# A change to a kernel

A Trainium2 kernel in raw Bass. Each change is traced through the code before it is run; then its result is given, and at the end why.

## The inputs

From the reference program:

~~~python
kernel_name = 'mk_perceiver_d1_seqx_r8_3b9205'
~~~

The reference program's inputs, by name, type and shape:

~~~text
x: float32 [32, 64, 512]
ctx_4096: float32 [32, 128, 512]
L0_xattn_Wq_d: float32 [512, 64]
L0_xattn_W_qk: float32 [64, 512]
L0_xattn_Wkv_d: float32 [512, 32]
L0_xattn_Wv_u: float32 [32, 512]
L0_attn_Wqkv: float32 [512, 384]
L0_attn_bqkv: float32 [384]
L0_attn_Wo: float32 [128, 512]
L0_attn_bo: float32 [512]
L0_ffn_weight: float32 [512, 512]
L0_ffn_hadamard: float32 [512, 512]
~~~

## The kernel

This version passes the check below. Parts that the changes do not touch are left out, as marked.

~~~python
from contextlib import ExitStack
import numpy as np
import concourse.bass as bass
from concourse import mybir
F32 = mybir.dt.float32
BF16 = mybir.dt.bfloat16
ALU = mybir.AluOpType
ACT = mybir.ActivationFunctionType
AX = mybir.AxisListType
P = 128
B, SQ, SKV, E = 32, 64, 128, 512
PAIRS = B // 2
EC = E // P
NH, LAT = 16, 32
LQ = E // 8
D2 = E // 4
EPS = 1e-5
ROUND = 1.5 * 2.0 ** 23
QMAX, QMIN, FLOOR = 7.0, -8.0, 1e-5
LOOP = (2, 6)
def perceiver_kernel(nc, x_rows, x_cols, ctx_cols, wq_d, w_qk, wkv_d, wv_u, wqkv, bqkv, wo, bo, weight, hadamard, out):
    with ExitStack() as ctx:
        def sb(name, shape, dt=F32):
            return ctx.enter_context(nc.sbuf_tensor(name, shape, dt))
        def sem(name):
            return ctx.enter_context(nc.semaphore(name))
# ... lines 27 to 34 left out
        bo_row = sb("bo_row", [P, E])
        bv_wide = sb("bv_wide", [P, P])
        const_row = sb("const_row", [P, E])
# ... lines 38 to 42 left out
        tern_t = sb("tern_t", [P, EC, E], BF16)
# ... lines 44 to 49 left out
        ident = sb("ident", [P, P])
# ... lines 51 to 57 left out
        xr = sb("xr", [P, 2, E])
        stat1 = sb("stat1", [P, 6])
        mv1 = sb("mv1", [P, 2])
        aux1 = sb("aux1", [P, 1])
        qk_scale = sb("qk_scale", [P, 1])
        lat = sb("lat", [P, P + 2 * SKV])
        q_t = sb("q_t", [P, 2, 2, EC, SQ])
        ckv = sb("ckv", [P, 2, 2 * SKV])
# ... lines 66 to 69 left out
        prob_t = sb("prob_t", [P, 4, EC, P])
# ... lines 71 to 85 left out
        mx2 = sb("mx2", [P, 1])
        nmx2 = sb("nmx2", [P, 1])
        p2 = sb("p2", [P, P])
        sum2 = sb("sum2", [P, 1])
        rsum2 = sb("rsum2", [P, 1])
        p2t = sb("p2t", [P, P])
# ... lines 92 to 108 left out
        ps = ctx.enter_context(nc.psum_tensor("ps", [P, 8, 512], F32))
        B1, B2, B3, B4 = 4, 5, 6, 7
        def alone(i):
            return isinstance(i, int) and i <= 0
        def query_bank(i):
            return B2 if isinstance(i, int) and i == 0 else 0
        qit_bank = ps[:, B4, :].bitcast(BF16)[:, 0:E]
        ld_w = {k: sem("ld_" + k) for k in ("wq", "wkv", "wqk", "wv", "wqkv", "b", "wo", "w", "had")}
        ld_xt = [sem(f"ld_xt{i}") for i in range(2)]
        ld_ct = [sem(f"ld_ct{i}") for i in range(2)]
        ld_xr = [sem(f"ld_xr{i}") for i in range(2)]
# ... lines 120 to 128 left out
        made = {k: sem("made_" + k) for k in (
            "lat", "qt", "ckv", "ckvk", "s", "pt", "u", "xo", "x2t", "qk", "v", "s2", "p2t", "o2t", "wo", "x3t", "had", "qit", "int")}
        read = {k: sem("read_" + k) for k in (
            "lat", "qt", "ckv", "ckvk", "pt", "u", "xo", "x2t", "qk", "v", "p2t", "o2t", "wo", "x3t", "had", "qit", "int")}
        done = {k: sem("done_" + k) for k in (
            "stat1", "mv1", "aux1", "qk_scale", "mx", "nmx", "exp", "sum", "rsum", "xm", "stat2", "mv2", "aux2", "rstd2",
            "x2n", "x2b", "mx2", "nmx2", "exp2", "rsum2", "stat3", "mv3", "aux3", "rstd3", "floor3", "amax", "step", "qinv",
            "qi", "qscale", "res")}
        def after(eng, s, pair, per=1):
            if isinstance(pair, int) and pair < 0:
                return
            eng.wait_ge(s, (pair + 1) * per)
        def pipeline(body):
            def at(i):
                body(i, i // 2, i % 2, 0 <= i + 1 < PAIRS, 0 <= i < PAIRS, 0 <= i - 1 < PAIRS, 0 <= i - 2 < PAIRS)
            for i in range(-1, 2 * LOOP[0]):
                at(i)
            return at
        def looped(eng, body):
            at = pipeline(body)
            with eng.Fori(*LOOP) as j:
                body(j * 2, j, 0, True, True, True, True)
                body(j * 2 + 1, j, 1, True, True, True, True)
            for i in range(2 * LOOP[1], PAIRS + 2):
                at(i)
        block = ctx.enter_context(nc.Block())
        @block.sync
        def _(sp):
            def load_queries(pair, par):
                sp.dma_start(xt[:, par], x_cols[bass.ds(pair, 1)].rearrange("o p c t -> (o p) c t")).then_inc(ld_xt[par], 16)
            def load_context(pair, par):
                sp.dma_start(ct[:, par], ctx_cols[bass.ds(pair, 1)].rearrange("o p c t -> (o p) c t")).then_inc(ld_ct[par], 16)
            def load_rows(pair, par):
                after(sp, read["xo"], pair - 2)
                sp.dma_start(xr[:, par], x_rows[bass.ds(pair, 1)].rearrange("o p e -> (o p) e")).then_inc(ld_xr[par], 16)
            def store(pair, par):
                after(sp, done["res"], pair)
                sp.dma_start(out[bass.ds(pair, 1)].rearrange("o p e -> (o p) e"), res[:, par]).then_inc(res_free[par], 16)
            sp.dma_start(wq_raw[:], wq_d.rearrange("(c p) n -> p c n", p=P)).then_inc(ld_w["wq"], 16)
            sp.dma_start(wkv_s[:], wkv_d.rearrange("(c p) n -> p c n", p=P)).then_inc(ld_w["wkv"], 16)
            load_queries(0, 0)
            load_context(0, 0)
            for r in range(2):
                sp.dma_start(wqk2[64 * r:64 * r + 64, :], w_qk).then_inc(ld_w["wqk"], 16)
            load_rows(0, 0)
            load_queries(1, 1)
            load_context(1, 1)
            for s in range(3):
                sp.dma_start(b_qkv[:, s:s + 1], bqkv.rearrange("(s p o) -> s p o", p=P, o=1)[s]).then_inc(ld_w["b"], 16)
            sp.dma_start(bo_row[:], bo.rearrange("(o n) -> o n", o=1).to_broadcast([P, E])).then_inc(ld_w["b"], 16)
            sp.dma_start(w_rows[:], weight.rearrange("(c p) n -> p c n", p=P)).then_inc(ld_w["w"], 16)
            sp.dma_start(wo_s[:], wo).then_inc(ld_w["wo"], 16)
            sp.wait_ge(zero_wv, 1)
            for r in range(4):
                sp.dma_start(wv_bd[32 * r:32 * r + 32, :, 32 * r:32 * r + 32],
                             wv_u.rearrange("l (c r d) -> l c r d", c=EC, r=4)[:, :, r, :]).then_inc(ld_w["wv"], 16)
            load_rows(1, 1)
            sp.dma_start(had_s[:], hadamard.rearrange("(c p) n -> p c n", p=P)).then_inc(ld_w["had"], 16)
            sp.dma_start(wqkv_s[:], wqkv.rearrange("(c p) n -> p c n", p=P)).then_inc(ld_w["wqkv"], 16)
            sp.wait_ge(made["lat"], 1)
            load_queries(2, 0)
            load_context(2, 0)
            def body(i, k, par, front, cross, self_, quant):
                pre = isinstance(i, int)
                if not pre or 3 <= i < PAIRS + 3:
                    store(i - 3, 1 - par)
                if not pre or 0 <= i < PAIRS - 3:
                    after(sp, made["lat"], i + 1)
                    if pre and i == 0:
                        load_queries(i + 3, 1)
                    elif par == 1:
                        load_queries(i + 3, 0)
                        if not pre or i + 4 < PAIRS:
                            load_queries(i + 4, 1)
                    load_context(i + 3, 1 - par)
                if not pre or 1 <= i < PAIRS - 1:
                    load_rows(i + 1, 1 - par)
            looped(sp, body)
            for h in range(2):
                sp.wait_ge(half_res, h + 1)
                cols = slice(h * E // 2, (h + 1) * E // 2)
                sp.dma_start(out[PAIRS - 1][:, cols], res[:, (PAIRS - 1) % 2, cols]).then_inc(last_stored, 16)
            sp.wait_ge(last_stored, 32)
            for par in range(2):
                sp.wait_ge(res_free[par], 16 * (1 + PAIRS // 2 - par))
        @block.gpsimd
        def _(pool):
            nc.gpsimd.memset(mean_w[:], 1.0 / E).then_inc(consts_set, 1)
            nc.gpsimd.memset(power[:], -0.5).then_inc(consts_set, 1)
            nc.gpsimd.memset(ident[:], 0.0).then_inc(ident_set, 1)
            nc.gpsimd.memset(ident_b[:], 0.0).then_inc(ident_set, 1)
            nc.gpsimd.memset(p2[:], 0.0).then_inc(consts_set, 1)
            pool.wait_ge(ident_set, 2)
            for m in (ident, ident_b):
                nc.gpsimd.affine_select(out=m[:], in_=m[:], compare_op=ALU.not_equal, fill=1.0, base=0,
                                        pattern=[[-1, P]], channel_multiplier=1).then_inc(ident_set, 1)
            nc.gpsimd.memset(wv_bd[:], 0.0).then_inc(zero_wv, 1)
            pool.wait_ge(consts_set, 3)
            for par in range(2):
                nc.gpsimd.memset(res[:, par, 0:1], 0.0).then_inc(res_free[par], 16)
            def hadamard_centred():
                pool.wait_ge(hmean_read, 1)
                for c in range(EC):
                    nc.gpsimd.tensor_tensor(had_s[:, c], had_s[:, c], had_mean[:], ALU.subtract).then_inc(had_ready, 1)
            def body(i, k, par, front, cross, self_, quant):
                if self_:
                    after(pool, done["aux2"], i - 1)
                    after(pool, done["x2n"], i - 2)
                    after(pool, made["x2t"], i - 2)
                    nc.gpsimd.tensor_tensor(rstd2[:], aux2[:, 0:1], power[:], ALU.pow).then_inc(done["rstd2"], 1)
                    pool.wait_ge(consts_set, 3)
                    after(pool, done["rstd2"], i - 1)
                    nc.gpsimd.tensor_scalar(x2n[:], x2[:], aux2[:, 1:2], rstd2[:], ALU.add, ALU.mult)\
                        .then_inc(done["x2n"], 1)
                if quant:
                    after(pool, done["aux3"], i - 2)
                    after(pool, done["step"], i - 3)
                    nc.gpsimd.tensor_tensor(rstd3[:], aux3[:], power[:], ALU.pow).then_inc(done["rstd3"], 1)
                    pool.wait_ge(consts_set, 3)
                    after(pool, done["rstd3"], i - 2)
                    nc.gpsimd.tensor_scalar(floor3[:], aux3[:], rstd3[:], FLOOR, ALU.mult, ALU.mult)\
                        .then_inc(done["floor3"], 1)
                if self_:
                    if isinstance(i, int) and i == 1:
                        pool.wait_ge(const_ready, 1)
                    after(pool, read["wo"], i - 2)
                    nc.gpsimd.tensor_tensor(x2b[:], x2[:], const_row[:], ALU.add).then_inc(done["x2b"], 1)
                if isinstance(i, int) and i == 1:
                    hadamard_centred()
                if front:
                    after(pool, done["aux1"], i + 1)
                    nc.gpsimd.tensor_tensor(qk_scale[:], aux1[:], power[:], ALU.pow).then_inc(done["qk_scale"], 1)
                if quant and not (isinstance(i, int) and i == PAIRS + 1):
                    after(pool, read["int"], i - 2)
                    pool.wait_ge(res_free[par], k * 16)
                    nc.gpsimd.tensor_tensor(res[:, par], prod[:], x3[:, par], ALU.add).then_inc(done["res"], 1)
            looped(pool, body)
        @block.scalar
        def _(act):
            def copy(dst, src):
                return nc.scalar.activation(dst, src, ACT.Copy)
            def body(i, k, par, front, cross, self_, quant):
                def exps(h0, h1):
                    for h in range(h0, h1):
                        last = nc.scalar.activation(prob[:, h, :], ps[:, h // 4, (h % 4) * P:(h % 4) * P + P], ACT.Exp,
                                                    bias=nmx[:, h:h + 1], scale=qk_scale[:])
                    return last
                def q_copy(slot, bank):
                    copy(q_t[:, slot], ps[:, bank, :].rearrange("p (c b q) -> p b c q", c=EC, b=2)).then_inc(read["qt"], 1)
                def pt_copy(r):
                    after(act, made["pt"], i * 4 + r)
                    copy(prob_t[:, r, :, :], ps[:, r, :].rearrange("p (c t) -> p c t", c=EC)).then_inc(read["pt"], 1)
                if cross:
                    after(act, done["nmx"], i * 2)
                    exps(0, 6)
                if quant:
                    after(act, made["x3t"], i - 2)
                    after(act, made["had"], i - 3)
                    copy(x3t[:], ps[:, B3, :].rearrange("p (c t) -> p c t", c=EC)).then_inc(read["x3t"], 1)
                if cross:
                    exps(6, 8).then_inc(done["exp"], 1)
                if front:
                    after(act, made["lat"], i + 1)
                    cols = slice(0 if alone(i) or par == 1 else P, P + 2 * SKV)
                    copy(lat[:, cols], ps[:, B2, cols]).then_inc(read["lat"], 1)
                if cross:
                    after(act, done["nmx"], i * 2 + 1)
                    exps(8, 11)
                if self_:
                    after(act, made["x2t"], i - 1)
                    copy(x2t[:], ps[:, B2, :].rearrange("p (c t) -> p c t", c=EC)).then_inc(read["x2t"], 1)
                if cross:
                    exps(11, 16).then_inc(done["exp"], 1)
                    if isinstance(i, int) and i == 1:
                        act.wait_ge(hmean_made, 1)
                        copy(had_mean[:], ps[:, B4, :]).then_inc(hmean_read, 1)
                    pt_copy(0)
                    pt_copy(1)
                if self_:
                    after(act, made["qk"], i - 1)
                    if isinstance(i, int) and i == 1:
                        act.wait_ge(ld_w["b"], 64)
                    nc.scalar.activation(q2[:], ps[:, B1, 0:P], ACT.Identity, bias=b_qkv[:, 0:1])
                    nc.scalar.activation(k2[:], ps[:, B1, P:2 * P], ACT.Identity, bias=b_qkv[:, 1:2])\
                        .then_inc(read["qk"], 1)
                    after(act, made["v"], i - 1)
                    copy(v2[:], ps[:, B2, 0:P]).then_inc(read["v"], 1)
                if front and par == 1 and not alone(i):
                    act.wait_ge(made["qt"], k + 3)
                    q_copy(0, 0)
                if cross:
                    pt_copy(2)
                    pt_copy(3)
                if front and alone(i):
                    after(act, made["qt"], i + 1)
                    q_copy(1 - par, query_bank(i))
                elif front and par == 1:
                    q_copy(1, 1)
                if self_:
                    after(act, done["nmx2"], i - 1)
                    after(act, done["rsum2"], i - 2)
                    for bb in range(2):
                        h = slice(64 * bb, 64 * bb + 64)
                        nc.scalar.activation(p2[h, h], ps[h, B3, 0:SQ], ACT.Exp, bias=nmx2[h, :], scale=float(D2) ** -0.5,
                                             accum_out=sum2[h, :]).then_inc(done["exp2"], 1)
                if front:
                    after(act, made["ckv"], i + 1)
                    copy(ckv[:, 1 - par], ps[:, B1, 0:2 * SKV]).then_inc(read["ckv"], 1)
                if self_:
                    after(act, made["p2t"], i - 1)
                    copy(p2t[:], ps[:, B3, 0:P]).then_inc(read["p2t"], 1)
                if isinstance(i, int) and i == 1:
                    act.wait_ge(row_made, 1)
                    copy(scale_row[:], ps[:, B4, :]).then_inc(row_read, 1)
                if cross:
                    after(act, made["u"], i)
                    after(act, made["xo"], i - 1)
                    copy(u_t[:], ps[:, B2, :].rearrange("p (c t) -> p c t", c=EC)).then_inc(read["u"], 1)
                if isinstance(i, int) and i == 0:
                    for half, bank in ((0, B4), (1, B3)):
                        act.wait_ge(ternt_made, half + 1)
                        copy(tern_t[:, 2 * half:2 * half + 2, :],
                             ps[:, bank, :].bitcast(BF16).rearrange("p (c o) -> p c o", c=2)).then_inc(ternt_read, 1)
                if self_:
                    after(act, made["o2t"], i - 1)
                    after(act, made["wo"], i - 2)
                    copy(o2t[:], ps[:, B3, 0:P]).then_inc(read["o2t"], 1)
                if front:
                    after(act, made["ckvk"], i + 1)
                    copy(ckv_k[:], ps[:, B1, 0:2 * P].rearrange("p (b l) -> p b l", b=2)[:, :, 0:LAT])\
                        .then_inc(read["ckvk"], 1)
            looped(act, body)
        @block.vector
        def _(dve):
            V = nc.vector
            dve.wait_ge(mean_made, 1)
            dve.wait_ge(ld_w["wq"], 16)
            V.tensor_tensor(wq_c[:], wq_raw[:], ps[:, B4, 0:LQ].unsqueeze(1).to_broadcast([P, EC, LQ]),
                            ALU.subtract).then_inc(wq_ready, 1)
            dve.wait_ge(ident_set, 4)
            V.tensor_reduce(fold[:], ident[:].rearrange("p (r l) -> p l r", r=4), AX.X, ALU.add).then_inc(fold_made, 1)
            dve.wait_ge(fold_made, 1)
            V.tensor_copy(fold4[:], fold[:].unsqueeze(1).to_broadcast([P, 4, LAT])).then_inc(fold_made, 1)
            def ternary():
                dve.wait_ge(ld_w["w"], 16)
                V.tensor_reduce(w_abs[:], w_rows[:], AX.X, ALU.add, apply_absolute_value=True).then_inc(wabs_done, 1)
                dve.wait_ge(wabs_done, 1)
                V.tensor_scalar(w_scale[:], w_abs[:], 1.0 / E, FLOOR, ALU.mult, ALU.max).then_inc(wscale_done, 1)
                dve.wait_ge(wscale_done, 1)
                V.tensor_scalar(w_half[:], w_scale[:], 0.5, None, ALU.mult)
                V.tensor_scalar(w_nhalf[:], w_scale[:], -0.5, None, ALU.mult).then_inc(whalf_done, 1)
                V.tensor_copy(w_wide[:], w_scale[:].unsqueeze(2).to_broadcast([P, EC, P])).then_inc(wide_done, 1)
                dve.wait_ge(whalf_done, 1)
                for c in range(EC):
                    if c:
                        dve.wait_ge(tern_done, c)
                    V.tensor_scalar(w_neg[:], w_rows[:, c, :], w_nhalf[:, c:c + 1], None, ALU.is_lt).then_inc(neg_done, 1)
                    dve.wait_ge(neg_done, c + 1)
                    V.scalar_tensor_tensor(tern[:, c, :], w_rows[:, c, :], w_half[:, c:c + 1], w_neg[:], ALU.is_gt,
                                           ALU.subtract).then_inc(tern_done, 1)
            def body(i, k, par, front, cross, self_, quant):
                def largest(pair, half):
                    h = slice(8 * half, 8 * half + 8)
                    V.tensor_reduce(mx[:, h], ps[:, 2 * half:2 * half + 2, :].rearrange("p r (c k) -> p (r c) k", c=EC),
                                    AX.X, ALU.max).then_inc(done["mx"], 1)
                    after(dve, done["qk_scale"], pair)
                    dve.wait_ge(done["mx"], pair * 2 + 1 + half)
                    V.tensor_scalar(nmx[:, h], mx[:, h], qk_scale[:], -1.0, ALU.mult, ALU.mult).then_inc(done["nmx"], 1)
                def sums(half):
                    h = slice(8 * half, 8 * half + 8)
                    dve.wait_ge(done["exp"], i * 2 + 1 + half)
                    V.tensor_reduce(sum_a[:, h], prob[:, h, :], AX.X, ALU.add).then_inc(done["sum"], 1)
                if self_:
                    after(dve, made["xo"], i - 1)
                    after(dve, done["rsum"], i - 1)
                    V.tensor_tensor(xm[:], ps[:, B1, :].rearrange("p (h d) -> p h d", h=NH),
# ... lines 405 to 411 left out
                    after(dve, read["xo"], i - 1)
                    V.bn_stats(stat2[:], x2[:]).then_inc(done["stat2"], 1)
                    dve.wait_ge(ld_w["wq"], 16)
                    after(dve, done["stat2"], i - 1)
                    V.bn_aggr(mv2[:], stat2[:]).then_inc(done["mv2"], 1)
                    after(dve, done["mv2"], i - 1)
                    V.tensor_scalar(aux2[:, 1:2], mv2[:, 0:1], -1.0, None, ALU.mult)
                    V.tensor_scalar(aux2[:, 0:1], mv2[:, 1:2], EPS, None, ALU.add).then_inc(done["aux2"], 1)
                if cross:
                    largest(i, 1)
                if isinstance(i, int) and i == 0:
                    dve.wait_ge(ld_w["b"], 64)
                    V.tensor_copy(bv_wide[:], b_qkv[:, 2:3].to_broadcast([P, P])).then_inc(bvw_done, 1)
                    ternary()
                    dve.wait_ge(cb_made, 1)
                    V.tensor_tensor(const_row[:], ps[:, B4, :], bo_row[:], ALU.add).then_inc(const_ready, 1)
                if quant:
                    after(dve, read["wo"], i - 2)
                    V.bn_stats(stat3[:], x3[:, par]).then_inc(done["stat3"], 1)
                    dve.wait_ge(ld_w["wq"], 16)
                    after(dve, done["stat3"], i - 2)
                    V.bn_aggr(mv3[:], stat3[:]).then_inc(done["mv3"], 1)
                    after(dve, done["mv3"], i - 2)
                    after(dve, done["floor3"], i - 3)
                    V.tensor_scalar(aux3[:], mv3[:, 1:2], EPS, None, ALU.add).then_inc(done["aux3"], 1)
                    after(dve, made["had"], i - 2)
                    V.tensor_reduce(amax[:], ps[:, B4, :], AX.X, ALU.max, apply_absolute_value=True)\
# ... lines 439 to 446 left out
                    after(dve, done["qinv"], i - 2)
                    V.tensor_scalar(z[:], ps[:, B4, :], qinv[:], ROUND, ALU.mult, ALU.add).then_inc(read["had"], 1)
                    after(dve, read["had"], i - 2)
                    V.tensor_scalar(qi[:], z[:], ROUND, QMAX, ALU.subtract, ALU.min).then_inc(done["qi"], 1)
                if cross:
                    after(dve, done["rsum"], i - 1)
                    sums(0)
                    sums(1)
                if self_:
                    after(dve, made["s2"], i - 1)
                    V.tensor_reduce(mx2[:], ps[:, B3, 0:SQ], AX.X, ALU.max).then_inc(done["mx2"], 1)
                    after(dve, done["mx2"], i - 1)
                    V.tensor_scalar(nmx2[:], mx2[:], -float(D2) ** -0.5, None, ALU.mult).then_inc(done["nmx2"], 1)
                if quant:
                    after(dve, made["qit"], i - 2)
                    V.tensor_scalar(qi_t[:], qit_bank.rearrange("p (c t) -> p c t", c=EC), QMIN, None, ALU.max)\
                        .then_inc(read["qit"], 1)
                if front:
                    dve.wait_ge(ld_xr[1 - par], (k + par + 1) * 16)
                    after(dve, made["lat"], i + 1)
                    V.bn_stats(stat1[:], xr[:, 1 - par]).then_inc(done["stat1"], 1)
                    dve.wait_ge(ld_w["wq"], 16)
                    after(dve, done["stat1"], i + 1)
                    V.bn_aggr(mv1[:], stat1[:]).then_inc(done["mv1"], 1)
                    after(dve, done["mv1"], i + 1)
                    after(dve, done["qk_scale"], i)
                    V.tensor_scalar(aux1[:], mv1[:, 1:2], EPS, float(LAT), ALU.add, ALU.mult).then_inc(done["aux1"], 1)
                if cross:
                    after(dve, done["sum"], i, 2)
                    after(dve, done["xm"], i - 1)
# ... lines 477 to 481 left out
                if quant:
                    after(dve, read["int"], i - 3)
                    V.tensor_scalar(qscale[:], step_raw[:], rstd3[:], None, ALU.mult).then_inc(done["qscale"], 1)
                if front:
                    after(dve, made["s"], i + 1)
                    largest(i + 1, 0)
                if quant:
# ... lines 489 to 492 left out
                    if isinstance(i, int) and i == 2:
                        dve.wait_ge(row_read, 1)
                    if isinstance(i, int) and i == PAIRS + 1:
                        for h in range(2):
# ... lines 497 to 499 left out
                            V.scalar_tensor_tensor(prod[:, cols], ps[:, B4 - h, 0:E // 2], qscale[:], scale_row[:, cols],
                                                   ALU.mult, ALU.mult).then_inc(half_prod, 1)
                            dve.wait_ge(half_prod, h + 1)
                            V.tensor_tensor(res[:, par, cols], prod[:, cols], x3[:, par, cols], ALU.add)\
                                .then_inc(half_res, 1)
                    else:
                        V.scalar_tensor_tensor(prod[:], ps[:, B4, :], qscale[:], scale_row[:], ALU.mult, ALU.mult)\
                            .then_inc(read["int"], 1)
                if self_:
                    after(dve, made["wo"], i - 1)
# ... lines 510 to 516 left out
        def _(pe):
            def keep_busy(count, bank):
                for _ in range(count):
                    pe.matmul(ps[:, bank, 0:P], mean_w[:], mean_w[:], start=True, stop=True)
            pe.wait_ge(consts_set, 3)
            keep_busy(4, 0)
            pe.wait_ge(ld_w["wq"], 16)
            for c in range(EC):
                mm = pe.matmul(ps[:, B4, 0:LQ], mean_w[:], wq_raw[:, c, :], start=(c == 0), stop=(c == EC - 1))
# ... lines 526 to 529 left out
            def wide_bias():
                pe.wait_ge(bvw_done, 1)
                pe.wait_ge(ld_w["wo"], 16)
                pe.matmul(ps[:, B4, :], bv_wide[:], wo_s[:], start=True, stop=True).then_inc(cb_made, 1)
            def wide_scale():
                pe.wait_ge(wide_done, 1)
                pe.wait_ge(hmean_read, 1)
                for o in range(EC):
                    mm = pe.matmul(ps[:, B4, o * P:(o + 1) * P], w_wide[:, o, :], ident[:], start=True, stop=True)
                mm.then_inc(row_made, 1)
            def hadamard_mean():
                pe.wait_ge(ld_w["had"], 16)
                pe.wait_ge(ternt_read, 1)
                for c in range(EC):
                    mm = pe.matmul(ps[:, B4, :], mean_w[:], had_s[:, c, :], start=(c == 0), stop=(c == EC - 1))
                mm.then_inc(hmean_made, 1)
            def ternary_transposed(half, bank):
                pe.wait_ge(tern_done, EC)
                if half == 0:
                    pe.wait_ge(const_ready, 1)
                for c in range(2):
                    for o in range(EC):
                        col = (EC * c + o) * P
                        mm = pe.transpose(ps[:, bank, :].bitcast(BF16)[:, col:col + P],
                                          tern[:, o, (2 * half + c) * P:(2 * half + c + 1) * P], ident_b[:])
                mm.then_inc(ternt_made, 1)
            def body(i, k, par, front, cross, self_, quant):
                first = isinstance(i, int)
                def transposed(r):
                    if r % 2 == 0:
                        pe.wait_ge(done["exp"], i * 2 + r // 2 + 1)
                    for c in range(EC):
                        mm = pe.transpose(ps[:, r, c * P:(c + 1) * P], prob[:, 4 * r + c, :], ident[:])
                    mm.then_inc(made["pt"], 1)
                if self_:
                    after(pe, read["u"], i - 1)
                    if cross:
                        after(pe, read["ckvk"], i)
                    if first and i == 1:
                        pe.wait_ge(ld_w["wv"], 64)
                    for c in range(EC):
                        mm = pe.matmul(ps[:, B1, c * P:(c + 1) * P], u_t[:, c, :], wv_bd[:, c, :], start=True, stop=True)
# ... lines 572 to 591 left out
                            pe.matmul(ps[64 * t:64 * t + 64, B2, 0:P], wq_c[:, c, :], xt[:, t, c, :],
                                      start=(c == 0), stop=(c == EC - 1))
                if front:
                    pe.wait_ge(ld_ct[1 - par], (k + par + 1) * 16)
                    if first and i == -1:
                        pe.wait_ge(ld_w["wkv"], 16)
                    for c in range(EC):
                        mm = pe.matmul(ps[32 * c:32 * c + 32, B2, P:P + 2 * SKV], wkv_s[:, c, :], ct[:, 1 - par, c, :],
                                       start=True, stop=True)
                    mm.then_inc(made["lat"], 1)
                if first and i == 1:
                    hadamard_mean()
                if quant:
                    if first and i >= PAIRS:
                        keep_busy(2, 0)
                    after(pe, read["x3t"], i - 2)
                    after(pe, read["int"], i - 3)
                    if first and i == 2:
                        pe.wait_ge(row_read, 1)
                        pe.wait_ge(had_ready, EC)
                    for c in range(EC):
                        mm = pe.matmul(ps[:, B4, :], x3t[:, c, :], had_s[:, c, :], start=(c == 0), stop=(c == EC - 1))
                    mm.then_inc(made["had"], 1)
                if self_:
# ... lines 616 to 620 left out
                    mm.then_inc(made["x2t"], 1)
                def projected():
                    if first and i == -1:
                        pe.wait_ge(ld_w["wqk"], 32)
                        pe.wait_ge(fold_made, 2)
                    if alone(i):
                        for c in range(EC):
                            mm = pe.matmul(ps[:, query_bank(i), c * P:(c + 1) * P], wqk2[:, c * P:(c + 1) * P], lat[:, 0:P],
                                           start=True, stop=True)
                        mm.then_inc(made["qt"], 1)
                    pe.matmul(ps[:, B1, 0:2 * SKV], fold4[:].rearrange("p r l -> p (r l)"), lat[:, P:P + 2 * SKV],
                              start=True, stop=True).then_inc(made["ckv"], 1)
                if cross:
                    if first and i == 0:
                        keep_busy(10, B3)
                    transposed(0)
                    transposed(1)
                if first and i == 0:
                    after(pe, read["lat"], i + 1)
                    projected()
                    wide_bias()
                if self_:
                    if first and i == PAIRS:
                        keep_busy(2, 0)
                    after(pe, read["x2t"], i - 1)
                    if first and i == 1:
                        pe.wait_ge(ld_w["wqkv"], 16)
                    for s in range(2):
                        for c in range(EC):
# ... lines 650 to 656 left out
                if front and par == 1 and not alone(i):
                    pe.wait_ge(read["pt"], i * 4 + 2)
                    for c in range(EC):
                        for t in range(2):
                            g = slice(64 * t, 64 * t + 64)
                            mm = pe.matmul(ps[:, t, c * P:(c + 1) * P], wqk2[g, c * P:(c + 1) * P], lat[g, 0:P],
                                           start=True, stop=True)
                    mm.then_inc(made["qt"], 1)
                if cross:
                    transposed(2)
# ... lines 667 to 671 left out
                if self_:
                    if first and i == PAIRS:
                        keep_busy(2, 0)
                    after(pe, read["qk"], i - 1)
                    if first and i == 1:
                        pe.wait_ge(ternt_read, 2)
                    for bb in range(2):
                        h = slice(64 * bb, 64 * bb + 64)
                        mm = pe.matmul(ps[h, B3, 0:SQ], q2[:, h], k2[:, h], start=True, stop=True)
                    mm.then_inc(made["s2"], 1)
                    if first and i == PAIRS:
                        keep_busy(5, 0)
# ... lines 684 to 694 left out
                    projected()
                    if first and i == -1:
                        keep_busy(2, B3)
                if cross:
                    pe.wait_ge(read["pt"], i * 4 + 4)
                    after(pe, read["ckvk"], i)
                    if first and i == 0:
                        pe.wait_ge(read["qt"], 2)
                    if self_:
                        after(pe, read["v"], i - 1)
# ... lines 705 to 708 left out
                                           ckv_k[:, bb, :],
                                           prob_t[:, r, :, 64 * bb:64 * bb + 64], start=True, stop=True)
                    mm.then_inc(made["u"], 1)
                if self_:
                    after(pe, done["exp2"], i - 1, 2)
                    pe.transpose(ps[:, B3, 0:P], p2[:], ident[:]).then_inc(made["p2t"], 1)
                if front:
                    if alone(i):
                        after(pe, read["qt"], i + 1)
                    elif par == 1:
                        pe.wait_ge(read["qt"], 2 * k + 4)
                    after(pe, read["ckv"], i + 1)
                    if cross:
                        pe.wait_ge(read["pt"], i * 4 + 4)
                    for c in range(EC):
                        for r in range(4):
                            g = slice(32 * r, 32 * r + 32)
                            for bb in range(2):
                                mm = pe.matmul(ps[64 * bb:64 * bb + 64, r, c * P:(c + 1) * P], q_t[g, 1 - par, bb, c, :],
                                               ckv[g, 1 - par, bb * SKV:(bb + 1) * SKV], start=True, stop=True)
                    mm.then_inc(made["s"], 1)
                if self_:
                    after(pe, read["p2t"], i - 1)
                    after(pe, read["v"], i - 1)
                    pe.matmul(ps[:, B3, 0:P], v2[:], p2t[:], start=True, stop=True).then_inc(made["o2t"], 1)
                if front:
                    for bb in range(2):
                        mm = pe.transpose(ps[:, B1, bb * P:(bb + 1) * P], ckv[:, 1 - par, bb * SKV:(bb + 1) * SKV], ident[:])
                    mm.then_inc(made["ckvk"], 1)
                if quant:
# ... lines 739 to 747 left out
                    else:
                        for c in range(EC):
                            mm = pe.matmul(ps[:, B4, :], qi_t[:, c, :], tern_t[:, c, :], start=(c == 0), stop=(c == EC - 1))
                        mm.then_inc(made["int"], 1)
                if first and i == 0:
                    ternary_transposed(0, B4)
                    ternary_transposed(1, B3)
                if self_:
                    if first and i == PAIRS:
                        keep_busy(1, 0)
                    after(pe, read["o2t"], i - 1)
                    pe.matmul(ps[:, B3, :], o2t[:], wo_s[:], start=True, stop=True).then_inc(made["wo"], 1)
            looped(pe, body)
def kernel(x, ctx_4096, L0_xattn_Wq_d, L0_xattn_W_qk, L0_xattn_Wkv_d, L0_xattn_Wv_u, L0_attn_Wqkv, L0_attn_bqkv,
# ... lines 762 to 775 left out
    for name, a in named:
        a = np.ascontiguousarray(a)
        arrays[name] = a
        args.append(nc.dram_tensor(name, a.shape, mybir.dt.from_np(a.dtype), kind="ExternalInput").ap())
    args.append(nc.dram_tensor("y", (PAIRS, P, E), F32, kind="ExternalOutput").ap())
# ... lines 781 to 784 left out
~~~

## The check

Each version is built for the chip and then run in the instruction-level simulator with its race detector on. The run must end, and the outputs must be finite and agree with the reference within bounds. A version can fail by a data race, a semaphore race, a deadlock, NaN or inf, wrong values, a read of memory that it has not written, or a refusal by the build. The simulator fills memory that was never written with NaN and refuses most reads of bytes that still belong to an earlier tile.

## Change 1, to the kernel above

~~~diff
--- before.py
+++ after.py
@@ -278,6 +278,12 @@
                 def pt_copy(r):
                     after(act, made["pt"], i * 4 + r)
                     copy(prob_t[:, r, :, :], ps[:, r, :].rearrange("p (c t) -> p c t", c=EC)).then_inc(read["pt"], 1)
+                def latents():
+                    after(act, made["lat"], i + 1)
+                    cols = slice(0 if alone(i) or par == 1 else P, P + 2 * SKV)
+                    copy(lat[:, cols], ps[:, B2, cols]).then_inc(read["lat"], 1)
+                if isinstance(i, int) and i == 0:
+                    latents()
                 if cross:
                     after(act, done["nmx"], i * 2)
                     exps(0, 6)
@@ -287,10 +293,8 @@
                     copy(x3t[:], ps[:, B3, :].rearrange("p (c t) -> p c t", c=EC)).then_inc(read["x3t"], 1)
                 if cross:
                     exps(6, 8).then_inc(done["exp"], 1)
-                if front:
-                    after(act, made["lat"], i + 1)
-                    cols = slice(0 if alone(i) or par == 1 else P, P + 2 * SKV)
-                    copy(lat[:, cols], ps[:, B2, cols]).then_inc(read["lat"], 1)
+                if front and not (isinstance(i, int) and i == 0):
+                    latents()
                 if cross:
                     after(act, done["nmx"], i * 2 + 1)
                     exps(8, 11)
@@ -302,7 +306,8 @@
                     if isinstance(i, int) and i == 1:
                         act.wait_ge(hmean_made, 1)
                         copy(had_mean[:], ps[:, B4, :]).then_inc(hmean_read, 1)
-                    pt_copy(0)
+                    if not (isinstance(i, int) and i == 0):
+                        pt_copy(0)
                     pt_copy(1)
                 if self_:
                     after(act, made["qk"], i - 1)
@@ -319,10 +324,10 @@
                 if cross:
                     pt_copy(2)
                     pt_copy(3)
-                if front and alone(i):
+                if isinstance(i, int) and i == -1:
                     after(act, made["qt"], i + 1)
                     q_copy(1 - par, query_bank(i))
-                elif front and par == 1:
+                elif front and par == 1 and not alone(i):
                     q_copy(1, 1)
                 if self_:
                     after(act, done["nmx2"], i - 1)
@@ -331,7 +336,7 @@
                         h = slice(64 * bb, 64 * bb + 64)
                         nc.scalar.activation(p2[h, h], ps[h, B3, 0:SQ], ACT.Exp, bias=nmx2[h, :], scale=float(D2) ** -0.5,
                                              accum_out=sum2[h, :]).then_inc(done["exp2"], 1)
-                if front:
+                if front and not (isinstance(i, int) and i == 0):
                     after(act, made["ckv"], i + 1)
                     copy(ckv[:, 1 - par], ps[:, B1, 0:2 * SKV]).then_inc(read["ckv"], 1)
                 if self_:
@@ -344,11 +349,6 @@
                     after(act, made["u"], i)
                     after(act, made["xo"], i - 1)
                     copy(u_t[:], ps[:, B2, :].rearrange("p (c t) -> p c t", c=EC)).then_inc(read["u"], 1)
-                if isinstance(i, int) and i == 0:
-                    for half, bank in ((0, B4), (1, B3)):
-                        act.wait_ge(ternt_made, half + 1)
-                        copy(tern_t[:, 2 * half:2 * half + 2, :],
-                             ps[:, bank, :].bitcast(BF16).rearrange("p (c o) -> p c o", c=2)).then_inc(ternt_read, 1)
                 if self_:
                     after(act, made["o2t"], i - 1)
                     after(act, made["wo"], i - 2)
@@ -357,6 +357,11 @@
                     after(act, made["ckvk"], i + 1)
                     copy(ckv_k[:], ps[:, B1, 0:2 * P].rearrange("p (b l) -> p b l", b=2)[:, :, 0:LAT])\
                         .then_inc(read["ckvk"], 1)
+                if isinstance(i, int) and i == 1:
+                    for half, bank in ((0, B4), (1, B2)):
+                        act.wait_ge(ternt_made, half + 1)
+                        copy(tern_t[:, 2 * half:2 * half + 2, :],
+                             ps[:, bank, :].bitcast(BF16).rearrange("p (c o) -> p c o", c=2)).then_inc(ternt_read, 1)
             looped(act, body)
         @block.vector
         def _(dve):
@@ -369,15 +374,19 @@
             V.tensor_reduce(fold[:], ident[:].rearrange("p (r l) -> p l r", r=4), AX.X, ALU.add).then_inc(fold_made, 1)
             dve.wait_ge(fold_made, 1)
             V.tensor_copy(fold4[:], fold[:].unsqueeze(1).to_broadcast([P, 4, LAT])).then_inc(fold_made, 1)
-            def ternary():
+            def weight_sizes():
                 dve.wait_ge(ld_w["w"], 16)
                 V.tensor_reduce(w_abs[:], w_rows[:], AX.X, ALU.add, apply_absolute_value=True).then_inc(wabs_done, 1)
+            def weight_scales():
                 dve.wait_ge(wabs_done, 1)
                 V.tensor_scalar(w_scale[:], w_abs[:], 1.0 / E, FLOOR, ALU.mult, ALU.max).then_inc(wscale_done, 1)
                 dve.wait_ge(wscale_done, 1)
                 V.tensor_scalar(w_half[:], w_scale[:], 0.5, None, ALU.mult)
                 V.tensor_scalar(w_nhalf[:], w_scale[:], -0.5, None, ALU.mult).then_inc(whalf_done, 1)
                 V.tensor_copy(w_wide[:], w_scale[:].unsqueeze(2).to_broadcast([P, EC, P])).then_inc(wide_done, 1)
+                dve.wait_ge(cb_made, 1)
+                V.tensor_tensor(const_row[:], ps[:, B4, :], bo_row[:], ALU.add).then_inc(const_ready, 1)
+            def ternary():
                 dve.wait_ge(whalf_done, 1)
                 for c in range(EC):
                     if c:
@@ -387,6 +396,7 @@
                     V.scalar_tensor_tensor(tern[:, c, :], w_rows[:, c, :], w_half[:, c:c + 1], w_neg[:], ALU.is_gt,
                                            ALU.subtract).then_inc(tern_done, 1)
             def body(i, k, par, front, cross, self_, quant):
+                first = isinstance(i, int)
                 def largest(pair, half):
                     h = slice(8 * half, 8 * half + 8)
                     V.tensor_reduce(mx[:, h], ps[:, 2 * half:2 * half + 2, :].rearrange("p r (c k) -> p (r c) k", c=EC),
@@ -398,6 +408,21 @@
                     h = slice(8 * half, 8 * half + 8)
                     dve.wait_ge(done["exp"], i * 2 + 1 + half)
                     V.tensor_reduce(sum_a[:, h], prob[:, h, :], AX.X, ALU.add).then_inc(done["sum"], 1)
+                def row_variance():
+                    dve.wait_ge(ld_xr[1 - par], (k + par + 1) * 16)
+                    after(dve, made["lat"], i + 1)
+                    V.bn_stats(stat1[:], xr[:, 1 - par]).then_inc(done["stat1"], 1)
+                    dve.wait_ge(ld_w["wq"], 16)
+                    after(dve, done["stat1"], i + 1)
+                    V.bn_aggr(mv1[:], stat1[:]).then_inc(done["mv1"], 1)
+                    after(dve, done["mv1"], i + 1)
+                    after(dve, done["qk_scale"], i)
+                    V.tensor_scalar(aux1[:], mv1[:, 1:2], EPS, float(LAT), ALU.add, ALU.mult).then_inc(done["aux1"], 1)
+                def second_max():
+                    after(dve, made["s2"], i - 1)
+                    V.tensor_reduce(mx2[:], ps[:, B3, 0:SQ], AX.X, ALU.max).then_inc(done["mx2"], 1)
+                    after(dve, done["mx2"], i - 1)
+                    V.tensor_scalar(nmx2[:], mx2[:], -float(D2) ** -0.5, None, ALU.mult).then_inc(done["nmx2"], 1)
                 if self_:
                     after(dve, made["xo"], i - 1)
                     after(dve, done["rsum"], i - 1)
@@ -417,14 +442,28 @@
                     after(dve, done["mv2"], i - 1)
                     V.tensor_scalar(aux2[:, 1:2], mv2[:, 0:1], -1.0, None, ALU.mult)
                     V.tensor_scalar(aux2[:, 0:1], mv2[:, 1:2], EPS, None, ALU.add).then_inc(done["aux2"], 1)
-                if cross:
+                if cross and not (first and i == 1):
                     largest(i, 1)
-                if isinstance(i, int) and i == 0:
+                if first and i == 0:
                     dve.wait_ge(ld_w["b"], 64)
                     V.tensor_copy(bv_wide[:], b_qkv[:, 2:3].to_broadcast([P, P])).then_inc(bvw_done, 1)
+                    dve.wait_ge(made["qt"], 2)
+                    V.tensor_copy(q_t[:, 1], ps[:, B2, :].rearrange("p (c b q) -> p b c q", c=EC, b=2)).then_inc(read["qt"], 1)
+                    dve.wait_ge(made["ckv"], 2)
+                    V.tensor_copy(ckv[:, 1], ps[:, B1, 0:2 * SKV]).then_inc(read["ckv"], 1)
+                    sums(0)
+                    dve.wait_ge(made["pt"], 1)
+                    V.tensor_copy(prob_t[:, 0, :, :], ps[:, 0, :].rearrange("p (c t) -> p c t", c=EC)).then_inc(read["pt"], 1)
+                    row_variance()
+                    weight_sizes()
+                    sums(1)
+                    dve.wait_ge(made["s"], 2)
+                    largest(1, 0)
+                    largest(1, 1)
+                    weight_scales()
+                if first and i == 1:
                     ternary()
-                    dve.wait_ge(cb_made, 1)
-                    V.tensor_tensor(const_row[:], ps[:, B4, :], bo_row[:], ALU.add).then_inc(const_ready, 1)
+                    second_max()
                 if quant:
                     after(dve, read["wo"], i - 2)
                     V.bn_stats(stat3[:], x3[:, par]).then_inc(done["stat3"], 1)
@@ -448,29 +487,18 @@
                     V.tensor_scalar(z[:], ps[:, B4, :], qinv[:], ROUND, ALU.mult, ALU.add).then_inc(read["had"], 1)
                     after(dve, read["had"], i - 2)
                     V.tensor_scalar(qi[:], z[:], ROUND, QMAX, ALU.subtract, ALU.min).then_inc(done["qi"], 1)
-                if cross:
+                if cross and not (first and i == 0):
                     after(dve, done["rsum"], i - 1)
                     sums(0)
                     sums(1)
-                if self_:
-                    after(dve, made["s2"], i - 1)
-                    V.tensor_reduce(mx2[:], ps[:, B3, 0:SQ], AX.X, ALU.max).then_inc(done["mx2"], 1)
-                    after(dve, done["mx2"], i - 1)
-                    V.tensor_scalar(nmx2[:], mx2[:], -float(D2) ** -0.5, None, ALU.mult).then_inc(done["nmx2"], 1)
+                if self_ and not (first and i == 1):
+                    second_max()
                 if quant:
                     after(dve, made["qit"], i - 2)
                     V.tensor_scalar(qi_t[:], qit_bank.rearrange("p (c t) -> p c t", c=EC), QMIN, None, ALU.max)\
                         .then_inc(read["qit"], 1)
-                if front:
-                    dve.wait_ge(ld_xr[1 - par], (k + par + 1) * 16)
-                    after(dve, made["lat"], i + 1)
-                    V.bn_stats(stat1[:], xr[:, 1 - par]).then_inc(done["stat1"], 1)
-                    dve.wait_ge(ld_w["wq"], 16)
-                    after(dve, done["stat1"], i + 1)
-                    V.bn_aggr(mv1[:], stat1[:]).then_inc(done["mv1"], 1)
-                    after(dve, done["mv1"], i + 1)
-                    after(dve, done["qk_scale"], i)
-                    V.tensor_scalar(aux1[:], mv1[:, 1:2], EPS, float(LAT), ALU.add, ALU.mult).then_inc(done["aux1"], 1)
+                if front and not (first and i == 0):
+                    row_variance()
                 if cross:
                     after(dve, done["sum"], i, 2)
                     after(dve, done["xm"], i - 1)
@@ -482,7 +510,7 @@
                 if quant:
                     after(dve, read["int"], i - 3)
                     V.tensor_scalar(qscale[:], step_raw[:], rstd3[:], None, ALU.mult).then_inc(done["qscale"], 1)
-                if front:
+                if front and not (first and i == 0):
                     after(dve, made["s"], i + 1)
                     largest(i + 1, 0)
                 if quant:
@@ -539,14 +567,16 @@
                 mm.then_inc(row_made, 1)
             def hadamard_mean():
                 pe.wait_ge(ld_w["had"], 16)
-                pe.wait_ge(ternt_read, 1)
+                pe.wait_ge(const_ready, 1)
                 for c in range(EC):
                     mm = pe.matmul(ps[:, B4, :], mean_w[:], had_s[:, c, :], start=(c == 0), stop=(c == EC - 1))
                 mm.then_inc(hmean_made, 1)
             def ternary_transposed(half, bank):
                 pe.wait_ge(tern_done, EC)
                 if half == 0:
-                    pe.wait_ge(const_ready, 1)
+                    pe.wait_ge(row_read, 1)
+                else:
+                    pe.wait_ge(read["u"], 2)
                 for c in range(2):
                     for o in range(EC):
                         col = (EC * c + o) * P
@@ -592,6 +622,8 @@
                             pe.matmul(ps[64 * t:64 * t + 64, B2, 0:P], wq_c[:, c, :], xt[:, t, c, :],
                                       start=(c == 0), stop=(c == EC - 1))
                 if front:
+                    if first and i == 2:
+                        pe.wait_ge(ternt_read, 2)
                     pe.wait_ge(ld_ct[1 - par], (k + par + 1) * 16)
                     if first and i == -1:
                         pe.wait_ge(ld_w["wkv"], 16)
@@ -607,7 +639,7 @@
                     after(pe, read["x3t"], i - 2)
                     after(pe, read["int"], i - 3)
                     if first and i == 2:
-                        pe.wait_ge(row_read, 1)
+                        pe.wait_ge(ternt_read, 1)
                         pe.wait_ge(had_ready, EC)
                     for c in range(EC):
                         mm = pe.matmul(ps[:, B4, :], x3t[:, c, :], had_s[:, c, :], start=(c == 0), stop=(c == EC - 1))
@@ -632,12 +664,13 @@
                               start=True, stop=True).then_inc(made["ckv"], 1)
                 if cross:
                     if first and i == 0:
-                        keep_busy(10, B3)
+                        keep_busy(4, B4)
+                        after(pe, read["lat"], i + 1)
+                        projected()
+                        keep_busy(8, B4)
                     transposed(0)
                     transposed(1)
                 if first and i == 0:
-                    after(pe, read["lat"], i + 1)
-                    projected()
                     wide_bias()
                 if self_:
                     if first and i == PAIRS:
@@ -673,8 +706,6 @@
                     if first and i == PAIRS:
                         keep_busy(2, 0)
                     after(pe, read["qk"], i - 1)
-                    if first and i == 1:
-                        pe.wait_ge(ternt_read, 2)
                     for bb in range(2):
                         h = slice(64 * bb, 64 * bb + 64)
                         mm = pe.matmul(ps[h, B3, 0:SQ], q2[:, h], k2[:, h], start=True, stop=True)
@@ -695,7 +726,7 @@
                     projected()
                     if first and i == -1:
                         keep_busy(2, B3)
-                if cross:
+                def weighted_sum():
                     pe.wait_ge(read["pt"], i * 4 + 4)
                     after(pe, read["ckvk"], i)
                     if first and i == 0:
@@ -709,10 +740,7 @@
                                            ckv_k[:, bb, :],
                                            prob_t[:, r, :, 64 * bb:64 * bb + 64], start=True, stop=True)
                     mm.then_inc(made["u"], 1)
-                if self_:
-                    after(pe, done["exp2"], i - 1, 2)
-                    pe.transpose(ps[:, B3, 0:P], p2[:], ident[:]).then_inc(made["p2t"], 1)
-                if front:
+                def scores():
                     if alone(i):
                         after(pe, read["qt"], i + 1)
                     elif par == 1:
@@ -727,6 +755,15 @@
                                 mm = pe.matmul(ps[64 * bb:64 * bb + 64, r, c * P:(c + 1) * P], q_t[g, 1 - par, bb, c, :],
                                                ckv[g, 1 - par, bb * SKV:(bb + 1) * SKV], start=True, stop=True)
                     mm.then_inc(made["s"], 1)
+                if first and i == 0:
+                    scores()
+                if cross:
+                    weighted_sum()
+                if self_:
+                    after(pe, done["exp2"], i - 1, 2)
+                    pe.transpose(ps[:, B3, 0:P], p2[:], ident[:]).then_inc(made["p2t"], 1)
+                if front and not (first and i == 0):
+                    scores()
                 if self_:
                     after(pe, read["p2t"], i - 1)
                     after(pe, read["v"], i - 1)
@@ -749,9 +786,9 @@
                         for c in range(EC):
                             mm = pe.matmul(ps[:, B4, :], qi_t[:, c, :], tern_t[:, c, :], start=(c == 0), stop=(c == EC - 1))
                         mm.then_inc(made["int"], 1)
-                if first and i == 0:
+                if first and i == 1:
                     ternary_transposed(0, B4)
-                    ternary_transposed(1, B3)
+                    ternary_transposed(1, B2)
                 if self_:
                     if first and i == PAIRS:
                         keep_busy(1, 0)
~~~

### Trace

1. Hunks in order.
- ACT: `latents()` at i=0 moves ahead of the exps (B2, `lat`, read["lat"]).
- ACT: at i=0 `pt_copy(0)`, the q copy and the ckv copy are dropped (read["pt"], read["qt"], read["ckv"]).
- ACT: the `tern_t` copies move to the end of i=1, banks B4 and B2.
- DVE: `ternary` is split; the `const_row` add goes into `weight_scales`.
- DVE i=0: takes over the q, ckv and pt(0) copies, and runs `sums`, `row_variance`, `largest(1,0)`, `largest(1,1)`. At i=1: `ternary`, `second_max` early.
- PE: `hadamard_mean` waits const_ready; `ternary_transposed` waits row_read / read["u"]>=2 and runs at i=1; ternt_read waits at i=2.
- PE i=0: `keep_busy` on B4, `projected()` before the transposes, `scores()` before `weighted_sum()`.

2. read["pt"] now has two incrementers at i=0. DVE increments after `dve.wait_ge(made["pt"], 1)`; ACT increments three times after made["pt"] >= 2, 3, 4. ACT's `pt_copy(1)` does not wait on DVE's copy, so value 1 may come from either engine. Which waits sit on it? The printed ones at i=0 are `pe.wait_ge(read["pt"], i * 4 + 4)` = 4, met only by all four increments. `i * 4 + 2` needs par == 1; at i=1 it is 6, after PE's own wait for 4, and increments 5 and 6 are ACT's. Lines 667 to 671 are left out and not guessed at. The printed waits are unambiguous.

3. read["qt"] and read["ckv"]. Increment 1 is ACT at i=-1, increment 2 is DVE at i=0, after made["qt"] >= 2 / made["ckv"] >= 2. PE at i=-1 in the scores waits read["qt"] >= 1 and read["ckv"] >= 1 before made["s"], and issues `projected()` of i=0 later. So 1 precedes 2. Increment 3 (ACT, i=1) follows made["qt"] >= k+3 = 3, produced after PE's i=0 wait for 2. The sequence is fixed.

4. B2 and B1 in the early `projected()` at i=0. B2 holds the latents until ACT's copy; `after(pe, read["lat"], 1)` waits for 2, which is that copy. B1 holds the i=-1 ckvk transposes, read by ACT's `copy(ckv_k...)` at the end of i=-1. Is that read complete? It precedes `latents()` on ACT, and ACT's queue is strict FIFO. Does the wait deadlock? `latents()` needs made["lat"] >= 2, issued earlier by PE at i=0. `weighted_sum` writes B2 after `pe.wait_ge(read["qt"], 2)`, which covers DVE's copy. The ckvk transposes into B1 follow `after(pe, read["ckv"], 1)`. Closed by those waits.

5. DVE's writes of `q_t[:, 1]` and `ckv[:, 1]`: slot 1 is first written here; `scores()` at i=0 reads slot 1-par = 1 after both waits. Bank 0 read by DVE while PE does `transposed(1)` into bank 1, and ACT reads bank 1: different banks. ACT's exps on bank 0 ended before done["exp"] >= 1.

6. Deadlock walk at i=0. DVE: largest(0,1), bvw_done, made qt 2, made ckv 2, sums(0) (exp 1), made pt 1, row_variance (ld_xr[1] >= 16, made lat 2, qk_scale >= 1), weight_sizes, sums(1) (exp 2), made s 2, largest(1,·) needing done["qk_scale"] >= 2, cb_made. Pool at i=0 waits only done["aux1"] >= 2 and gives qk_scale 2. PE reaches `scores()` with read pt 4 from ACT and DVE. No cycle. At i=1, PE `hadamard_mean` waits const_ready, given in DVE i=0. `ternary_transposed` waits tern_done 4 (DVE early in i=1), row_read (ACT i=1) and read["u"] 2. DVE's `second_max` waits made["s2"] 1, needing ACT's read["qk"], which follows pt_copy(0,1) of i=1, needing nmx 3 and 4, both given at i=0. No cycle either.

7. `qk_scale` overwritten at i=0. Pool writes it after done["aux1"] >= 2. ACT's exps of pair 0 read `scale=qk_scale[:]` through `exps(11, 16)`, which ends with done["exp"] = 2. In the passing code DVE ran `sums(0)`, `sums(1)` before the row variance, so aux1 2 came after `dve.wait_ge(done["exp"], 2)`. In the new order `row_variance()` comes after `sums(0)` and before `sums(1)`. Does anything else place exp 2 before aux1 2? Besides the `ld_w` waits and waits on DVE's own results, the waits ahead of it on DVE at i=0 are made qt 2, made ckv 2, exp 1, made pt 1, ld_xr, made lat 2, qk_scale 1.
- made pt 1 comes from `transposed(0)`, r=0, waiting done["exp"] >= 0*2+0+1 = 1. Only `transposed(2)` waits for 2.
- Pool at i=0: self_ and quant are false, so its only wait is aux1.
No chain reaches exp 2. Pool's write of `qk_scale` is unordered with ACT's reads in `exps(8, 11)` and `exps(11, 16)` at i=0. This is a write-after-read race on SBUF, and in time it may also scale heads 8 to 15 with pair 1's value.

8. `mx`/`nmx` with `largest(1, 0)` and `largest(1, 1)` at i=0. They follow `sums(1)` (exp 2), so `nmx` is free. done["mx"] waits are 3 and 4, matching the counts (i=-1 gives 1, largest(0,1) gives 2). In order.

9. `sum_a` and done["sum"]: sums at i=0 give 2, as `after(dve, done["sum"], 0, 2)` needs. The dropped rsum wait had pair -1 and was empty.

10. B4 sequence. `keep_busy` at i=0 writes B4; DVE's wq_ready read of B4 came before PE's first latents, through waits in lines left out. Then `wide_bias`, DVE read (const_ready), `hadamard_mean`, ACT read (hmean_read), `wide_scale`, ACT read (row_read), ternary half 0, ACT read, and i=2 waits ternt_read 1. Each link has its wait.

11. B2 at i=2. `pe.wait_ge(ternt_read, 2)` sits under `if front`, after the query matmuls into B2. At i=1 those write both halves for par == 1, per `cols`; at i=2 (par 0) ACT copies from column P only, suggesting none run, but their condition is in lines left out. The second `tern_t` half is read by PE after that wait. No printed fault.

12. Weighing. The semaphores with two incrementers close at their printed waits, and no cycle was found. The `qk_scale` write at i=0 lacks any ordering against ACT's second-half exps on every schedule, as the detector judges by semaphore chains. It is met in i=0, before any output comparison. The forecast is a data race on `qk_scale`; wrong values or a complaint about read["pt"] rank below it.

Verdict before the run: it fails with a data race (chance of passing: 6 in 100).

### Result

The version failed with a data race.

~~~text
RaceCondition: Single-core race (core 0)
WRITE(qk_scale) without proper synchronization with prior op READ(qk_scale) which is Activation instruction #21, but this WRITE is only synchronized with Activation instructions through #13.
Prior Instruction I-464 : ACT Activation out=[dt.float32@prob_set+1920:[[2048, 128], [1, 128]]] in=[dt.float32@ps_set+1920:[[4096, 128], [1, 128]], dt.float32@nmx_set+15:[[16, 128], [1, 1]], dt.float32@qk_scale_set:[[1, 128], [1, 1]], 0] func=ActivationFunctionType.Exp  update:S[done_exp]++1
Current Instruction I-218 :  PL TensorTensor wait:S[done_aux1]>=2 out=[dt.float32@qk_scale_set:[[1, 128], [1, 1]]] in=[dt.float32@aux1_set:[[1, 128], [1, 1]], dt.float32@power_set:[[1, 128], [1, 1]]] op=AluOpType.pow  update:S[done_qk_scale]++1
~~~

## Trying a fix

Step 7 found this fault. The Pool write I-218 (`wait:S[done_aux1]>=2`) is synchronized with ACT only through #13, while I-464, instruction #21, reads `qk_scale` for `prob_set+1920`, head 15. Moving `row_variance()` behind `sums(1)` restores `done["exp"] >= 2` ahead of `done["aux1"]`.

~~~diff
--- before.py
+++ after.py
@@ -455,7 +455,7 @@
                     dve.wait_ge(made["pt"], 1)
                     V.tensor_copy(prob_t[:, 0, :, :], ps[:, 0, :].rearrange("p (c t) -> p c t", c=EC)).then_inc(read["pt"], 1)
-                    row_variance()
                     weight_sizes()
                     sums(1)
+                    row_variance()
                     dve.wait_ge(made["s"], 2)
                     largest(1, 0)
~~~

DVE now waits `done["exp"] >= 2` in `sums(1)` before it raises `done["aux1"]` to 2, so the Pool write follows all sixteen exps. No count changes. `largest(1, 0)` still finds `done["qk_scale"] >= 2` coming, and the exps wait for nothing that `row_variance()` gives, so no cycle is added. The remaining risk is a second fault at i=1 or i=2, in the moved ternary work on B4 and B2, where some lines are left out. Chance of passing: 82 in 100.

The patched version passed the check.

The run confirms that, in this check, `row_variance()` behind `sums(1)` removes the race and that no second fault shows at i=1 or i=2; the patched version was not run on a chip. It cures the fault. It gives up doing `bn_stats` and `bn_aggr` of pair 1 before the wait for the second half of the exps. A wait for `done["exp"]` at 2 in Pool before the `qk_scale` write is another place.

## Why change 1 failed

The rule is the message's: a write must be synchronized with another engine's earlier reads of the same bytes. The Trainium skill, "Trainium Architecture — The Big Picture", says engines run in parallel and synchronize only through semaphores.

Before the change, `sums(1)` and its `dve.wait_ge(done["exp"], i * 2 + 1 + half)` ran ahead of the `aux1` write and protected `qk_scale`.

A chip is exposed too: if Pool writes first, some of heads 8 to 15 of pair 0 use pair 1's scale (not run).

The trace in hindsight. The forecast was right. Step 7 decided it, with the pair and the wait that the message names, and it holds. No second fault was named. The patched version keeps the two incrementers of read["pt"], read["qt"] and read["ckv"] and the B1, B2 and B4 orders, so the checker accepts what steps 2 to 4, 10 and 11 concluded. Steps 2, 10 and 11 rested partly on left-out lines; step 11 inferred the query matmuls' condition from `cols`.

To carry over. When a producer is moved ahead of a wait on its own engine, follow its increment to the write it releases on another engine. Check that every earlier reader of that single-slot buffer still lies behind some wait in the chain.
